# Masked cross-attention block with a gated, multi-layer feed-forward network

A Trainium2 kernel in raw Bass, and a series of changes to it. Each change is traced through the code, then its result is given.

The kernel handles 32 sequences of 128 tokens, two per tile, so there are 16 tiles. Each goes through layer norm, masked cross-attention, an output projection with a residual, and a feed-forward part made of a gate and up stage, two GELU layers and a last product. The tensor engine interleaves one tile's feed-forward products with attention work of later tiles; four one-bank PSUM tensors `F` and `G` and the four-bank `S` take its results, which the scalar and vector engines evacuate. Semaphores order the engines: `at(name, tile, k)` turns the per-tile counts in `PER` into a threshold. The feed-forward weights are loaded as 22 float32 chunks that Pool casts to float32r, counted by `chunk_cast`, and the runtime flags choose between products on the cast weights and products on the reloaded raw ones, whose loads `raw_loaded` counts.

## The inputs

The reference program's inputs, by name, type and shape:

~~~text
x: float32 [32, 128, 256]
ctx_2048: float32 [32, 128, 512]
mask_BxS2_fk1: float32 [32, 128]
L0_xattn_W_src: float32 [512, 512]
L0_xattn_b_src: float32 [512]
L0_xattn_W_tgt: float32 [256, 256]
L0_xattn_b_tgt: float32 [256]
L0_xattn_W_out: float32 [256, 512]
L0_xattn_b_out: float32 [256]
L0_ffn_w1_w: float32 [1024, 256]
L0_ffn_w1_s: float32 [1024]
L0_ffn_w2_w: float32 [1024, 256]
L0_ffn_w2_s: float32 [1024]
L0_ffn_h1_w: float32 [1024, 1024]
L0_ffn_h1_s: float32 [1024]
L0_ffn_h2_w: float32 [1024, 1024]
L0_ffn_h2_s: float32 [1024]
L0_ffn_w3_w: float32 [256, 1024]
L0_ffn_w3_s: float32 [256]
~~~

## The kernel

This version passes the check below. Parts that the changes do not touch are left out, as marked.

~~~python
import numpy as np
import concourse.bass as bass
from concourse import mybir
from contextlib import ExitStack
F32, F32R, I32 = mybir.dt.float32, mybir.dt.float32r, mybir.dt.int32
U16, BF16, F16 = mybir.dt.uint16, mybir.dt.bfloat16, mybir.dt.float16
ALU, ACT, AX = mybir.AluOpType, mybir.ActivationFunctionType, mybir.AxisListType
P = 128
B, D, DC, HID = 32, 256, 512, 1024
HEADS, DH = 8, 32
NB = 2
T = NB * P
TILES = B // NB
KD, KC, KH = D // P, DC // P, HID // P
ROWS = P // DH
SCALE = 1.0 / float(np.sqrt(DH))
EPS = 1e-5
LIFT = 2.0 ** 22
CH = 1024
CHUNKS = 2 * KD + 2 * KH + KH * D // CH
EARLY = 2 * KD
WARM = 8
PAD = 8
MASKED = -3.0e38
PER = dict(
    x_loaded=16, ctx_loaded=16, mrow_loaded=16, mcol_loaded=16,
    xn_ready=2, mask_bias_ready=1, stats1=4, veps1=1, rstd1=1, xb_ready=2, res_ready=1,
    xt_ready=2, x_written=16, xT_loaded=64, xt2_ready=2, x2_written=16, x2T_loaded=64,
    xt_done=1, k_done=2, q_done=1, v_done=1, xnT_ready=1, xnO_ready=1, kT_ready=2, qT_ready=2, vb_ready=1, v_ready=2,
    scores_done=1, masked=2, max_ready=2, negmax_ready=2, exp_ready=2, recip=2, probs_ready=2,
    pb_ready=2, p_written=16, p_loaded=64, av_done=2, upd_ready=2,
    o_done=2, x1_ready=2, stats2=4, veps2=2, rstd2=2, xn2_ready=2, x2t_done=2, x2hi_ready=2, x2_ready=2,
    gate_done=4, up_done=4, sil_ready=8, g_ready=8, mid_done=8, gelu_ready=16,
    x2f_ready=2, hi_ready=12, h_ready=12, out_done=2, scaled=1, y_ready=2, stored=16,
)
def program(nc, x, ctxT, mask_row, mask_col, wsT, wvT, wtT, woT, first_rows, second_rows, x_mask_1, w1T, w2T, h1T, h2T,
            w3T, out):
    st = ExitStack()
    with st:
        def sb(name, shape, dt=F32):
            return st.enter_context(nc.sbuf_tensor(name, shape, dt))
        def with_raw(name, k, m):
            at_byte = -(-nc.sbuf_base // 32) * 32
            rounded = sb(name, [P, k, m], F32R)
            return rounded, nc.alloc_sbuf_tensor_at(name + "_raw", [P, k, m], F32, offset=at_byte)
        W1, W1_raw = with_raw("W1", KD, HID)
        W2, W2_raw = with_raw("W2", KD, HID)
        H1, H1_raw = with_raw("H1", KH, HID)
        H2, H2_raw = with_raw("H2", KH, HID)
        W3, W3_raw = with_raw("W3", KH, D)
        WK, WV = sb("WK", [P, KC, D]), sb("WV", [P, KC, D])
        WQ, WO = sb("WQ", [P, KD, D]), sb("WO", [P, 2 * KD, D])
        NC = 2 * KD + NB + 4 * KH
# ... lines 54 to 80 left out
        p_dram = [nc.dram_tensor(f"p_dram{j}", (ROWS, P, HEADS * DH), F32, kind="Internal").ap() for j in range(NB)]
        pT = [pr[j][:].rearrange("p r c s -> p (r c s)").rearrange("p (t h b) -> p t h b", t=ROWS, h=HEADS)
              for j in range(NB)]
        x_dram = nc.dram_tensor("x_dram", (ROWS, P, KD * NB * DH), F32, kind="Internal").ap()
        x2_dram = nc.dram_tensor("x2_dram", (ROWS, P, KD * NB * DH), F32, kind="Internal").ap()
        def turned(buf):
            return buf[:].rearrange("p c t -> p (c t)").rearrange("p (a c j i) -> p a c j i", a=ROWS, c=KD, j=NB)
# ... lines 88 to 101 left out
        def cT_of(a):
            return cT_1 if isinstance(a, int) and a == 1 else cT[:]
        def x_of(a):
            return x_in_1 if isinstance(a, int) and a == 1 else x_in[:]
        def mrow_of(a):
            return mrow_1 if isinstance(a, int) and a == 1 else mrow
        F = [st.enter_context(nc.psum_tensor(f"F{i}", [P, 2, T], F32)) for i in range(2)]
        G = [st.enter_context(nc.psum_tensor(f"G{i}", [P, 2 * T], F32)) for i in range(2)]
        S = st.enter_context(nc.psum_tensor("S", [P, ROWS, NB, KD, P], F32))
        def s_bank(r):
            return S[:, r].rearrange("p j c s -> p (j c s)")
        def f_bank(i):
            return F[i][:].rearrange("p h t -> p (h t)")
# ... lines 115 to 117 left out
        def xt_bank(a):
            return f_bank(0) if isinstance(a, int) and a == 1 else G[0][:]
        def q_bank(a):
            return s_bank(1) if isinstance(a, int) and a == 1 else G[0][:]
        def k_part(a, c):
            return s_bank(c)[:, 0:T] if isinstance(a, int) and a == 0 else G[1][:, c * T:(c + 1) * T]
        def q_part(a, c):
            return f_bank(1)[:, 0:T] if isinstance(a, int) and a == 0 and c == 1 else q_bank(a)[:, c * T:(c + 1) * T]
        def v_bank(a):
            return f_bank(a) if isinstance(a, int) and a < 2 else G[1][:]
        def gate_banks(q):
            if q % 2:
                return F[0][:], F[1][:]
            return G[0][:].rearrange("p (h t) -> p h t", h=2), G[1][:].rearrange("p (h t) -> p h t", h=2)
        def mid_bank(f, q):
            if q in (6, 10) and isinstance(f, int) and (f == TILES - 1 or f in (0, TILES - 2) and q == 6):
                return G[0][:].rearrange("p (h t) -> p h t", h=2)
            return F[q % 2][:]
        def sem(name):
            return st.enter_context(nc.semaphore(name))
# ... lines 138 to 230 left out
        def at(name, tile, k):
            value = tile * PER[name] + k
            return max(value, 0) if isinstance(value, int) else value
# ... lines 234 to 239 left out
        def wait_x(engine, a):
            if isinstance(a, int) and a == 1:
                engine.wait_ge(x_loaded_1, 16)
            else:
                engine.wait_ge(x_loaded, 16 if isinstance(a, int) and a == 0 else at("x_loaded", a - 1, 16))
# ... lines 245 to 259 left out
        def high_halves(W):
            return W[:].rearrange("p k m -> p (k m)").bitcast(BF16).rearrange("p (k m two) -> p k m two", k=W.shape[1], two=2)[:, :, :, 1]
        def low_halves(n):
            return chunks[n][1].bitcast(U16).rearrange("p k (m two) -> p (k m) two", two=2)[:, :, 0]
        block = st.enter_context(nc.Block())
        @block.sync
        def _(sp):
            def load_ctx(m):
                sp.wait_ge(v_done, at("v_done", m - 1, 1))
                sp.dma_start(cT[:], ctxT[bass.ds(m, 1)].rearrange("o p n -> (o p) n")).then_inc(ctx_loaded, 16)
            def load_mask_row(m):
                last = 0 if isinstance(m, int) and m == 2 else m - 1
                sp.wait_ge(kT_ready, at("kT_ready", last, 2))
                sp.wait_ge(qT_ready, at("qT_ready", last, 2))
                sp.wait_ge(mask_bias_ready, at("mask_bias_ready", last, 1))
                sp.dma_start(mrow, mask_row[bass.ds(m, 1)].broadcast_to([P, T])).then_inc(mrow_loaded, 16)
            def load_mask_col(m):
                sp.wait_ge(v_ready, at("v_ready", m - 1, 2))
                sp.dma_start(mcol[:], mask_col[bass.ds(m, 1)].rearrange("o p n -> (o p) n")).then_inc(mcol_loaded, 16)
            def load_x(m):
                last = 0 if isinstance(m, int) and m == 2 else m - 1
                sp.wait_ge(xn_ready, at("xn_ready", last, 2))
                sp.wait_ge(xb_ready, at("xb_ready", last, 2))
                sp.dma_start(x_in[:], x[bass.ds(m, 1)].rearrange("o p n -> (o p) n")).then_inc(x_loaded, 16)
            def write_p(a, j):
                sp.wait_ge(pb_ready, at("pb_ready", a - 1, j + 1))
                sp.dma_start(p_dram[j].rearrange("s p n -> p s n"), pb[j][:]).then_inc(p_written[j], 16)
            def read_p(a, j):
                sp.wait_ge(p_written[j], at("p_written", a - 1, 16))
                for s in range(ROWS):
                    sp.dma_start(pr[j][s * DH:(s + 1) * DH].rearrange("p r c s -> p (r c s)").rearrange("p (t n) -> p t n", t=ROWS),
                                 p_dram[j][s].rearrange("(t a) n -> a t n", a=DH)).then_inc(p_loaded[j], 16)
            def turn_x(m):
# ... lines 293 to 295 left out
                sp.dma_start(x_dram.rearrange("q p n -> p q n"), xt[:].rearrange("p q c j i -> p q (c j i)")).then_inc(x_written, 16)
                sp.wait_ge(q_done, at("q_done", m - 1, 1))
                sp.wait_ge(xnO_ready, at("xnO_ready", m - 1, 1))
                sp.wait_ge(x_written, at("x_written", m - 3, 16))
                for q in range(ROWS):
# ... lines 301 to 313 left out
            def store(f):
                for j in range(NB):
                    sp.wait_ge(y_ready, at("y_ready", f, j + 1))
                    sp.dma_start(out[bass.ds(f * NB + j, 1)].rearrange("o p n -> (o p) n"),
                                 y[:, j, :]).then_inc(stored[j], 16)
# ... lines 319 to 335 left out
            def load_chunks(ns):
                for n in ns:
                    src, raw, _ = chunks[n]
                    sp.dma_start(raw, src).then_inc(chunk_loaded[n], 16)
# ... lines 340 to 354 left out
            load_chunks(range(EARLY + 5, EARLY + KH))
            sp.wait_ge(v_done, at("v_done", 0, 1))
            load_chunks(range(EARLY + KH, EARLY + KH + 2))
            sp.dma_start(cT[:], ctxT[2]).then_inc(ctx_loaded, 16)
# ... lines 359 to 364 left out
            with sp.Else():
                sp.wait_ge(chunk_cast, EARLY)
                for src, raw, _ in big[:2]:
                    sp.dma_start(raw[:], src).then_inc(raw_loaded, 16)
            load_mask_col(1)
            sp.wait_ge(flag_ready, 2)
# ... lines 371 to 373 left out
            with sp.Else():
                sp.wait_ge(chunk_cast, EARLY + KH)
                sp.wait_ge(up_done, at("up_done", 0, 4))
                sp.wait_ge(raw_loaded, 32)
                for src, raw, _ in big[:3]:
                    sp.dma_start(raw[:], src).then_inc(raw_loaded, 16)
                sp.wait_ge(chunk_cast, CHUNKS)
                for src, raw, _ in big[3:]:
                    sp.dma_start(raw[:], src).then_inc(raw_loaded, 16)
            load_mask_col(2)
            tile(0, 1, 3)
# ... lines 385 to 392 left out
        def _(pe):
            mm = nc.tensor.matmul
            def transposes_x(a):
# ... lines 396 to 400 left out
                for j in range(NB):
                    for c in range(KD):
                        ins = nc.tensor.transpose(xt_bank(a)[:, c * T + j * P:c * T + (j + 1) * P],
                                                  xn[:, j, c * P:(c + 1) * P], ident[:])
                ins.then_inc(xt_done, 1)
            def project_k_0(ks):
                for k in ks:
                    pe.wait_ge(k_step_loaded[k], 32)
                    for c in range(KD):
                        ins = mm(k_part(0, c), WK[:, k, c * P:(c + 1) * P], cT[:, k, :], start=k == 0, stop=k == KC - 1)
                        if k == KC - 1:
                            ins.then_inc(k_done, 1)
            def project_k(a, c):
                wait_ctx(pe, a)
                if isinstance(a, int) and a == 1:
                    pe.wait_ge(kT_ready, at("kT_ready", 0, 2))
                elif not isinstance(a, int) or a > 1:
                    pe.wait_ge(g_ready, at("g_ready", a - 2, KH - 2))
                for k in range(KC):
                    ins = mm(k_part(a, c), WK[:, k, c * P:(c + 1) * P], cT_of(a)[:, k, :],
                             start=k == 0, stop=k == KC - 1)
                ins.then_inc(k_done, 1)
            def project_q(a, cs=range(KD), ks=range(KD)):
                by_dma = not isinstance(a, int) or a > 2
                if by_dma:
                    pe.wait_ge(xT_loaded, at("xT_loaded", a - 3, 64))
                    pe.wait_ge(sil_ready, at("sil_ready", a - 2, KH - 2))
                else:
                    pe.wait_ge(xnT_ready, at("xnT_ready", a, 1))
                pe.wait_ge(wq_loaded, 16)
                if isinstance(a, int) and a == 1:
# ... lines 432 to 442 left out
                if cs[-1] == KD - 1 and ks[-1] == KD - 1:
                    ins.then_inc(q_done, 1)
            def project_v(a, js=range(NB)):
                pe.wait_ge(wv_loaded, 16)
                wait_ctx(pe, a)
                if isinstance(a, int) and a == 1:
                    pe.wait_ge(qT_ready, at("qT_ready", 0, 2))
                elif not isinstance(a, int) or a > 1:
                    pe.wait_ge(kT_ready, at("kT_ready", a, 2))
                for j in js:
                    for k in range(KC):
                        ins = mm(v_bank(a)[:, j * D:(j + 1) * D], cT_of(a)[:, k, j * P:(j + 1) * P], WV[:, k, :],
                                 start=k == 0, stop=k == KC - 1)
                if js[-1] == NB - 1:
                    ins.then_inc(v_done, 1)
            def scores(a):
                pe.wait_ge(masked, at("masked", a - 1, 2))
                if isinstance(a, int) and a == 1:
                    pe.wait_ge(x2_ready, at("x2_ready", 0, 2))
                    pe.wait_ge(x2f_ready, at("x2f_ready", 0, 2))
                    pe.wait_ge(qT_ready, at("qT_ready", 1, 2))
                for c in range(KD):
                    pe.wait_ge(kT_ready, at("kT_ready", a, c + 1))
                    pe.wait_ge(qT_ready, at("qT_ready", a, c + 1))
                    for j in range(NB):
                        for r in range(ROWS):
                            rows = slice(r * DH, (r + 1) * DH)
                            ins = mm(S[:, r, j, c, :], qT[rows, c, j * P:(j + 1) * P],
                                     kT[rows, c, j * P:(j + 1) * P], start=True, stop=True)
                ins.then_inc(scores_done, 1)
            def transpose_p_0(j, halves):
                for half in halves:
# ... lines 475 to 477 left out
                    else:
                        pe.wait_ge(v_ready, at("v_ready", 0, 2))
                        pe.wait_ge(ptV_ready, 1)
                        if half == 0:
# ... lines 482 to 489 left out
            def attend_0(j):
                pe.wait_ge(v_ready, at("v_ready", 0, 2))
                pe.wait_ge(ptA_ready, j + 1)
                pe.wait_ge(ptV_ready, j + 1)
# ... lines 494 to 499 left out
            def out_proj_x_0(j):
                pe.wait_ge(xnO_ready, at("xnO_ready", 0, 1))
                pe.wait_ge(wo_loaded, 16)
                if j == 0:
                    pe.wait_ge(qT_ready, at("qT_ready", 0, 2))
                else:
                    pe.wait_ge(ptA_ready, 1)
                for k in range(KD):
                    mm(o_banks[j][:, 0:D], xnO[:, k, j * P:(j + 1) * P], WO[:, k, :], start=k == 0, stop=False)
            def out_proj_u_0(j):
                pe.wait_ge(upd_ready, at("upd_ready", 0, j + 1))
                for k in range(KD):
                    ins = mm(o_banks[j][:, 0:D], upd[:, j, k, :], WO[:, KD + k, :], start=False, stop=k == KD - 1)
                ins.then_inc(o_done, 1)
            def transpose_x2_0(j):
                pe.wait_ge(xn2_ready, at("xn2_ready", 0, j + 1))
                for c in range(KD):
                    ins = nc.tensor.transpose(tail_banks[j][:, c * P:(c + 1) * P], xn2[:, j, c * P:(c + 1) * P], ident[:])
                ins.then_inc(x2t_done, 1)
            def attend(a):
                pe.wait_ge(v_ready, at("v_ready", a, 2))
                if isinstance(a, int) and a in (1, TILES - 1):
                    pe.wait_ge(gelu_ready, at("gelu_ready", a - 1, 6))
                else:
                    pe.wait_ge(qT_ready, at("qT_ready", a + 1, 2))
                for j in range(NB):
                    pe.wait_ge(p_loaded[j], at("p_loaded", a - 1, 64))
                    for c in range(KD):
                        for r in range(ROWS):
                            h = c * ROWS + r
                            to = G[0][r * DH:(r + 1) * DH, (j * KD + c) * P:(j * KD + c + 1) * P]
                            ins = mm(to.rearrange("p (t b) -> p t b", t=ROWS), v[:, j, h * DH:(h + 1) * DH],
                                     pT[j][:, :, r * KD + c, :], start=True, stop=True)
                ins.then_inc(av_done, 2)
            def out_proj(a):
                pe.wait_ge(xnO_ready, at("xnO_ready", a, 1))
                pe.wait_ge(wo_loaded, 16)
                if isinstance(a, int) and a == TILES - 1:
                    pe.wait_ge(g_ready, at("g_ready", a - 1, KH))
                else:
                    pe.wait_ge(vb_ready, at("vb_ready", a + 1, 1))
                for j in range(NB):
                    for k in range(2 * KD):
                        if j == 0 and k == KD:
                            pe.wait_ge(upd_ready, at("upd_ready", a, 2))
                        lhsT = xnO[:, k, j * P:(j + 1) * P] if k < KD else upd[:, j, k - KD, :]
                        ins = mm(G[1][:, j * D:(j + 1) * D], lhsT, WO[:, k, :], start=k == 0, stop=k == 2 * KD - 1)
                ins.then_inc(o_done, 2)
            def gate_product(bank, W, k, cols, low, first, last, general):
                if general:
                    return mm(bank, W[1][:, k, cols], (x2l if low else x2h)[:, k, :].bitcast(F32), start=first, stop=last)
                if low:
                    return mm(bank, high_halves(W[0])[:, k, cols], x2q[:, k, :], start=first, stop=last)
                return mm(bank, W[0][:, k, cols], x2h[:, k, :], start=first, stop=last)
            def part_product(bank, W, k, cols, part, first, last, general):
                if general:
                    return mm(bank, W[1][:, k, cols], part[:, k, :].bitcast(F32), start=first, stop=last)
                return mm(bank, W[0][:, k, cols], part[:, k, :], start=first, stop=last)
            def gate_group(bank, W, cols, lows, general):
                for low in lows:
                    for k in range(KD):
                        ins = gate_product(bank, W, k, cols, low, low == lows[0] and k == 0,
                                           low == lows[1] and k == KD - 1, general)
                return ins
            def gate_up(f, q, general):
                gate_bank, up_bank = gate_banks(q)
                pe.wait_ge(x2_ready, at("x2_ready", f, 2))
                if general:
                    pe.wait_ge(x2f_ready, at("x2f_ready", f, 2))
                if q == 1 and isinstance(f, int) and f == 0:
                    pe.wait_ge(xnT_ready, at("xnT_ready", 1, 1))
                elif q == 1:
                    pe.wait_ge(scaled[0], at("scaled", f - 1, 1))
                elif q > 1:
                    pe.wait_ge(sil_ready, at("sil_ready", f, 2 * q - 2))
                for h in range(2):
                    cols = slice((2 * q + h) * P, (2 * q + h + 1) * P)
                    ins = gate_group(gate_bank[:, h, :], (W1, W1_raw), cols, (h == 1, h == 0), general)
                ins.then_inc(gate_done, 1)
                if q == 0 and isinstance(f, int) and f == 0:
                    pe.wait_ge(kT_ready, at("kT_ready", 1, 2))
                elif q == 1 and isinstance(f, int) and f == 0:
                    pe.wait_ge(vb_ready, at("vb_ready", 1, 1))
                elif q == 1:
                    pe.wait_ge(scaled[1], at("scaled", f - 1, 1))
                elif q > 1:
                    pe.wait_ge(g_ready, at("g_ready", f, 2 * q - 2))
                for h in range(2):
                    cols = slice((2 * q + h) * P, (2 * q + h + 1) * P)
                    ins = gate_group(up_bank[:, h, :], (W2, W2_raw), cols, (h == 1, h == 0), general)
                ins.then_inc(up_done, 1)
            def middle_bank(f, q):
                if q == 4:
                    pe.wait_ge(sil_ready, at("sil_ready", f, KH))
                elif q == 5:
                    pe.wait_ge(g_ready, at("g_ready", f, KH))
                    if isinstance(f, int) and f == 0:
                        pe.wait_ge(vb_ready, at("vb_ready", 1, 1))
                elif q == 6 and isinstance(f, int) and f == 0:
                    pe.wait_ge(qT_ready, at("qT_ready", 2, 2))
                elif q == 6 and isinstance(f, int) and f >= TILES - 2:
                    pe.wait_ge(sil_ready, at("sil_ready", f, KH - 2))
                elif q == 7 and isinstance(f, int) and (f == 0 or f >= TILES - 2):
                    pe.wait_ge(gelu_ready, at("gelu_ready", f, 4))
                elif q == 8 and isinstance(f, int) and (f == 0 or f >= TILES - 2):
                    pe.wait_ge(gelu_ready, at("gelu_ready", f, 2))
                elif q == 10 and isinstance(f, int) and f == TILES - 1:
                    pe.wait_ge(gelu_ready, at("gelu_ready", f, 6))
                else:
                    pe.wait_ge(gelu_ready, at("gelu_ready", f, 2 * (q - 5)))
            def middle_steps(f, q, half, ks, general):
                W, hi, lo = ((H1, H1_raw), hAh, hAl) if q < 8 else ((H2, H2_raw), hBh, hBl)
                m = 2 * (q % 4) + half
                for k in ks:
                    if m == 0 and k % 2 == 0:
                        pe.wait_ge(h_ready, at("h_ready", f, q - 4 + k // 2 + 1))
                    cols = slice(m * P, (m + 1) * P)
                    part_product(mid_bank(f, q)[:, half, :], W, k, cols, hi, k == 0, False, general)
                    ins = part_product(mid_bank(f, q)[:, half, :], W, k, cols, lo, False, k == KH - 1, general)
                if half and ks[-1] == KH - 1:
                    ins.then_inc(mid_done, 1)
            def middle(f, q, half, general):
                if half == 0 and q == 4 and isinstance(f, int) and f == 0:
                    pe.wait_ge(chunk_cast, EARLY + KH)
                if half == 0:
                    middle_bank(f, q)
                middle_steps(f, q, half, range(KH), general)
            def second_layer_steps(ks, general):
                if ks[0] == 0:
                    if general:
                        pe.wait_ge(raw_loaded, 112)
                    middle_bank(0, 8)
                for k in ks:
                    pe.wait_ge(chunk_cast, EARLY + KH + k + 1)
                    middle_steps(0, 8, 0, (k,), general)
            def middle_three(f, q, general):
                three = (q, q + 1, q + 2)
                for ks in (range(4), (4, 5), (6, 7)):
                    for i in three:
                        if ks[0] == 0:
                            middle_bank(f, i)
                        middle_steps(f, i, 0, ks, general)
                for i in three:
                    middle_steps(f, i, 1, range(KH), general)
            def ffn_out(f, general):
                if isinstance(f, int) and f == 0:
                    pe.wait_ge(chunk_cast, CHUNKS)
                order = ((0, range(6)), (1, range(6)), (0, (6, 7)), (1, (6, 7)))
                if isinstance(f, int) and f == TILES - 1:
                    order = ((0, range(6)), (1, range(4)), (0, (6, 7)), (1, range(4, KH)))
                for j, ks in order:
                    if ks[0] == 0:
                        pe.wait_ge(gelu_ready, at("gelu_ready", f, 14 + 2 * j))
                    for k in ks:
                        if j == 0 and k % 2 == 0:
                            pe.wait_ge(h_ready, at("h_ready", f, 8 + k // 2 + 1))
                        for q, h in enumerate((hAh, hAl)):
# ... lines 657 to 659 left out
                                ins = mm(F[j][:, 0, :], lhsT.bitcast(F32), W3_raw[:, k, :], start=first, stop=last)
                            else:
                                ins = mm(F[j][:, 0, :], lhsT, W3[:, k, :], start=first, stop=last)
                    if ks[-1] == KH - 1:
                        ins.then_inc(out_done, 1)
            def gates_part(f, a, n, general):
                first = isinstance(f, int) and f == 0
                for q in range(4):
                    gate_up(f, q, general)
                    if first and q == 0:
                        scores(1)
                if n is not None:
                    if first:
                        transposes_x(2)
                    project_k(n, 0)
                    project_k(n, 1)
                    project_q(n)
                    project_v(n)
            def middle_part(f, a, n, general):
                first_scores = isinstance(f, int) and f in (0, TILES - 3)
                ends = isinstance(f, int) and f >= TILES - 2
                begun = isinstance(f, int) and f == 0
                for q in range(4, 12):
                    if q == 8 and begun:
                        second_layer_steps(range(KH // 2), general)
                    if q == 8 and first_scores:
                        scores(n)
                    if q == 8 and a is not None:
                        attend(a)
                    if q == 8 and n is not None and not first_scores:
                        scores(n)
                    if q == 8 and a is not None:
                        out_proj(a)
                    if ends and q < 7 or a is None and q in (8, 9, 10):
                        if q % 4 == 0:
                            middle_three(f, q, general)
                    elif q == 8 and begun:
                        second_layer_steps(range(KH // 2, KH), general)
                        middle(f, q, 1, general)
                    else:
                        for half in range(2):
                            middle(f, q, half, general)
                ffn_out(f, general)
            def first_attention():
                project_v(1, [0])
                transpose_p_0(0, (0, 1))
                out_proj_x_0(0)
                transpose_p_0(1, (0,))
                attend_0(0)
                transpose_p_0(1, (1,))
                out_proj_u_0(0)
                out_proj_x_0(1)
                attend_0(1)
                transposes_x(1)
                out_proj_u_0(1)
                project_v(1, [1])
                transpose_x2_0(0)
                project_q(1, [0], [0])
                transpose_x2_0(1)
                project_q(1, [0], [1])
# ... lines 720 to 745 left out
            early_exact = pe.value_load(flag[0:1, 0:1], min_val=0, max_val=1)
            with pe.If(early_exact):
                pe.wait_ge(chunk_cast, EARLY)
                gates_part(0, 1, 2, False)
                pe.wait_ge(flag_ready, 2)
                all_exact = pe.value_load(flag[0:1, 1:2], min_val=0, max_val=1)
                with pe.If(all_exact):
                    tiles(False)
                with pe.Else():
                    pe.wait_ge(raw_loaded, 80)
                    tiles(True)
            with pe.Else():
                pe.wait_ge(raw_loaded, 32)
                gates_part(0, 1, 2, True)
                pe.wait_ge(raw_loaded, 80)
                tiles(True)
        @block.scalar
        def _(act):
            fn = nc.scalar.activation
            def silu(f, q):
                gate_bank, _ = gate_banks(q)
                if q == 0 and isinstance(f, int) and f == 0:
                    act.wait_ge(gscols_ready, 1)
                for p in (2 * q, 2 * q + 1):
                    if not isinstance(f, int):
                        act.wait_ge(g_ready, at("g_ready", f, max(p - 3, 0)))
                    act.wait_ge(gate_done, at("gate_done", f, q + 1))
                    if isinstance(f, int) and (f or p > 3):
                        act.wait_ge(g_ready, at("g_ready", f, max(p - 3, 0)))
                    fn(sil[:, p % 4, :], gate_bank[:, p % 2, :], ACT.Silu, scale=gscols[:, p:p + 1]).then_inc(sil_ready, 1)
            def gelu(f, q):
                act.wait_ge(h_ready, at("h_ready", f, q - 1))
                act.wait_ge(mid_done, at("mid_done", f, q - 3))
                for m in (0, 1):
                    col = KH + 2 * q + m
                    fn(g[:, q % 2, m, :], mid_bank(f, q)[:, m, :], ACT.Gelu,
                       scale=scols[:, col:col + 1]).then_inc(gelu_ready, 1)
            def copy_xnT(a):
                act.wait_ge(xt_done, at("xt_done", a, 1))
                act.wait_ge(q_done, at("q_done", a - 1, 1))
                act.wait_ge(xnO_ready, at("xnO_ready", a - 1, 1))
                fn(xnT[:].rearrange("p c t -> p (c t)"), xt_bank(a), ACT.Copy).then_inc(xnT_ready, 1)
            def keep_xnT(a):
                if isinstance(a, int) and a < 3:
                    act.wait_ge(xnT_ready, at("xnT_ready", a, 1))
                else:
                    act.wait_ge(xT_loaded, at("xT_loaded", a - 3, 64))
                act.wait_ge(o_done, at("o_done", a - 1, 2))
                if isinstance(a, int) and a < 3:
                    fn(xnO[:], xnT[:], ACT.Copy).then_inc(xnO_ready, 1)
                else:
                    for k in range(KD):
                        ins = fn(xnO[:, k, :].rearrange("p (j a i) -> p a j i", j=NB, a=ROWS), turned(xnT)[:, :, k], ACT.Copy)
                    ins.then_inc(xnO_ready, 1)
            def exps(a, j):
                act.wait_ge(negmax_ready, at("negmax_ready", a, j + 1))
# ... lines 802 to 820 left out
            def scale_v(a):
                act.wait_ge(vb_ready, at("vb_ready", a, 1))
                act.wait_ge(mcol_loaded, at("mcol_loaded", a - 1, 16))
                act.wait_ge(av_done, at("av_done", a - 1, 2))
                for j in range(NB):
                    fn(v[:, j, :], vb[:, j, :], ACT.Copy, scale=mcol[:, j:j + 1]).then_inc(v_ready, 1)
            def copy_pT_0(j):
                act.wait_ge(pt_done, 2 * j + 1)
                fn(pr[j][:, :, 0, :], p_banks[j][0].rearrange("p (r t) -> p r t", r=ROWS), ACT.Copy).then_inc(ptA_ready, 1)
            def copy_upd_0(j):
                act.wait_ge(av_done, at("av_done", 0, j + 1))
                fn(upd[:, j].rearrange("p c t -> p (c t)"), tail_banks[j][:, 0:KD * P], ACT.Copy).then_inc(upd_ready, 1)
            def x2_hi_0(j):
                act.wait_ge(x2t_done, at("x2t_done", 0, j + 1))
                fn(x2h[:, :, j * P:(j + 1) * P], tail_banks[j][:, 0:KD * P].rearrange("p (c t) -> p c t", c=KD),
                   ACT.Copy).then_inc(x2hi_ready, 1)
            def copy_upd(a):
                act.wait_ge(av_done, at("av_done", a, 2))
                act.wait_ge(o_done, at("o_done", a - 1, 2))
                fn(upd[:].rearrange("p j c t -> p (j c t)"), G[0][:], ACT.Copy).then_inc(upd_ready, 2)
            def x2_hi(a):
                act.wait_ge(x2T_loaded, at("x2T_loaded", a - 1, 64))
                act.wait_ge(up_done, at("up_done", a - 1, 4))
                for k in range(KD):
                    fn(x2h[:, k, :].rearrange("p (j a i) -> p a j i", j=NB, a=ROWS), x2T[:, :, k], ACT.Copy).then_inc(x2hi_ready, 1)
# ... lines 846 to 900 left out
            act.wait_ge(firsts_loaded, 16)
            fn(gscols[:], scols[:, 0:2 * KH], ACT.Copy, scale=1.0 / LIFT).then_inc(gscols_ready, 1)
            x2_hi_0(0)
            x2_hi_0(1)
# ... lines 905 to 912 left out
        def _(dve):
            V = nc.vector
            def keep_residual(f):
                dve.wait_ge(x1_ready, at("x1_ready", f, 2))
                dve.wait_ge(y_ready, at("y_ready", f - 1, 2))
                V.tensor_copy(res[:], x1[:]).then_inc(res_ready, 1)
# ... lines 919 to 928 left out
            def ln1_apply(a):
                dve.wait_ge(rstd1, at("rstd1", a, 1))
                if isinstance(a, int) and a < 4:
                    dve.wait_ge(xt_done, at("xt_done", a - 1, 1))
                else:
                    dve.wait_ge(xt_ready, at("xt_ready", a - 4, 2))
# ... lines 935 to 937 left out
            def mask_bias(a):
                wait_mrow(dve, a)
                V.tensor_scalar(mbias[:], mrow_of(a), 0.0, MASKED, ALU.is_equal, ALU.mult).then_inc(mask_bias_ready, 1)
            def bias_mask_k(a, cs=range(KD)):
                wait_mrow(dve, a)
                dve.wait_ge(scores_done, at("scores_done", a - 1, 1))
                dve.wait_ge(k_done, at("k_done", a, 2))
                for c in cs:
                    V.scalar_tensor_tensor(kT[:, c, :], k_part(a, c), bcols[:, c:c + 1],
                                           mrow_of(a), ALU.add, ALU.mult).then_inc(kT_ready, 1)
            def bias_mask_q(a):
                wait_mrow(dve, a)
                dve.wait_ge(scores_done, at("scores_done", a - 1, 1))
                for c in range(KD):
                    if c == 0 and isinstance(a, int) and a == 0:
                        dve.wait_ge(q_first_done, 1)
                    else:
                        dve.wait_ge(q_done, at("q_done", a, 1))
                    V.scalar_tensor_tensor(qT[:, c, :], q_part(a, c), bcols[:, KD + c:KD + c + 1],
                                           mrow_of(a), ALU.add, ALU.mult).then_inc(qT_ready, 1)
            def bias_v(a):
                dve.wait_ge(v_done, at("v_done", a, 1))
                dve.wait_ge(v_ready, at("v_ready", a - 1, 2))
                dve.wait_ge(firsts_loaded, 16)
                V.tensor_tensor(vb[:], v_bank(a).rearrange("p (j n) -> p j n", j=NB),
                                    bv_bc.unsqueeze(1).broadcast_to([P, NB, D]), ALU.add).then_inc(vb_ready, 1)
            def bias_v_0():
                dve.wait_ge(v_done, at("v_done", 0, 1))
                dve.wait_ge(bv_masked, 1)
                dve.wait_ge(vb_ready, at("vb_ready", 0, 1))
                for j in range(NB):
                    V.scalar_tensor_tensor(v[:, j, :], v_bank(0)[:, j * D:(j + 1) * D], mcol_0[:, j:j + 1], vb[:, j, :],
                                           ALU.mult, ALU.add).then_inc(v_ready, 1)
            def mask_scores(a, j):
                dve.wait_ge(scores_done, at("scores_done", a, 1))
# ... lines 973 to 983 left out
            def normalise(a, j):
# ... lines 985 to 988 left out
                V.tensor_tensor(p8, p8, rden[:, j, :].unsqueeze(2).broadcast_to([P, HEADS, P]),
                                ALU.mult).then_inc(probs_ready, 1)
            def mask_max_0(j, half):
                rows, heads = slice(2 * half, 2 * half + 2), slice(half * HEADS // 2, (half + 1) * HEADS // 2)
                dve.wait_ge(scores_done, at("scores_done", 0, 1))
# ... lines 994 to 1013 left out
                else:
                    ins.then_inc(first_negmax, 1)
            def normalise_0(half):
                heads = slice(half * HEADS // 2, (half + 1) * HEADS // 2)
                if half:
# ... lines 1019 to 1026 left out
                ins = V.tensor_tensor(p4, p4, rden[:, 1, heads].unsqueeze(2).broadcast_to([P, HEADS // 2, P]), ALU.mult)
                ins.then_inc(probs_ready if half else first_probs, 1)
            def copy_pT_0(j):
                dve.wait_ge(pt_done, 2 * j + 2)
                V.tensor_copy(pr[j][:, :, 1, :], p_banks[j][1].rearrange("p (r t) -> p r t", r=ROWS)).then_inc(ptV_ready, 1)
# ... lines 1032 to 1048 left out
            def ln2_apply_0(j):
                dve.wait_ge(rstd2, at("rstd2", 0, j + 1))
                V.tensor_scalar(xn2[:, j, :], x1[:, j, :], mv2[:, j, 0:1], rs2[:, j:j + 1],
                                ALU.subtract, ALU.mult).then_inc(xn2_ready, 1)
# ... lines 1053 to 1106 left out
            def gate_times_up(f, q):
                _, up_bank = gate_banks(q)
                dve.wait_ge(up_done, at("up_done", f, q + 1))
                if q == 0 and isinstance(f, int) and f == 0:
                    dve.wait_ge(gscols_ready, 1)
                dve.wait_ge(h_ready, at("h_ready", f, max(q - 1, 0)))
                for p in (2 * q, 2 * q + 1):
# ... lines 1114 to 1140 left out
            def add_residual(f, j):
                dve.wait_ge(scaled[j], at("scaled", f, 1))
                V.tensor_tensor(y[:, j, :], y[:, j, :], res[:, j, :], ALU.add).then_inc(y_ready, 1)
            def count_low_bits(i, last):
                dve.wait_ge(act_looked, sum(n < last for n in on_act))
                dve.wait_ge(pool_looked, sum(n < last for n in on_pool))
                V.tensor_reduce(low_most[:, i:i + 1], low_bits[:, 0:last], AX.X, ALU.max).then_inc(counted, 1)
            def raise_flag(i):
                dve.wait_ge(low_summed, i + 1)
                V.tensor_scalar(flag[:, i:i + 1], most[:, i:i + 1], 0.0, 1.0, ALU.is_equal, ALU.mult).then_inc(flag_ready, 1)
# ... lines 1151 to 1270 left out
        def _(pool):
            Gp = nc.gpsimd
            def inverse_std1(a):
                pool.wait_ge(veps1, at("veps1", a, 1))
                Gp.tensor_tensor(rs1[:], ve1[:], neg_half[:], ALU.pow).then_inc(rstd1, 1)
            def add_bias(a):
                wait_x(pool, a)
                pool.wait_ge(x1_ready, at("x1_ready", a - 1, 2))
                pool.wait_ge(seconds_loaded, 16)
                for j in range(NB):
                    Gp.tensor_tensor(xb[:, j, :], x_of(a)[:, j, :], bo_bc, ALU.add).then_inc(xb_ready, 1)
            def inverse_std2(a):
                pool.wait_ge(veps2, at("veps2", a, 2))
                Gp.tensor_tensor(rs2[:], ve2[:], neg_half[:], ALU.pow).then_inc(rstd2, 2)
            def inverse_std2_0(j):
                pool.wait_ge(veps2, at("veps2", 0, j + 1))
                Gp.tensor_tensor(rs2[:, j:j + 1], ve2[:, j:j + 1], neg_half[:, 0:1], ALU.pow).then_inc(rstd2, 1)
            def sum_low_bits(i):
                pool.wait_ge(counted, i + 1)
                Gp.tensor_reduce(most[:, i:i + 1], low_most[:, i:i + 1], AX.C, ALU.max).then_inc(low_summed, 1)
            def mask_bv():
                pool.wait_ge(firsts_loaded, 16)
                Gp.tensor_scalar(vb[:, 0, :], bv_bc, mcol_0[:, 0:1], None, ALU.mult).then_inc(bv_masked, 1)
                Gp.tensor_scalar(vb[:, 1, :], bv_bc, mcol_0[:, 1:2], None, ALU.mult).then_inc(vb_ready, 1)
            def look(n):
                pool.wait_ge(chunk_loaded[n], 16)
                Gp.tensor_reduce(low_bits[0:1, n:n + 1], low_halves(n), AX.XYZWC, ALU.max).then_inc(pool_looked, 1)
            def cast(n):
                _, raw, W = chunks[n]
                for ns, looked in ((on_act, act_looked), (on_pool, pool_looked)):
                    if n in ns:
                        pool.wait_ge(looked, ns.index(n) + 1)
                Gp.tensor_copy(W, raw).then_inc(chunk_cast, 1)
            def tile(a, n, m):
                inverse_std2(a)
# ... lines 1306 to 1345 left out
            for n in range(EARLY + KH, CHUNKS - 2):
                if n % 2 == 0:
                    pool.wait_ge(h_ready, at("h_ready", 0, 5 + (n - EARLY - KH) // 2))
                cast(n)
            for n in range(CHUNKS - 2, CHUNKS):
# ... lines 1351 to 1356 left out
def kernel(x, ctx_2048, mask_BxS2_fk1, L0_xattn_W_src, L0_xattn_b_src, L0_xattn_W_tgt, L0_xattn_b_tgt,
# ... lines 1358 to 1361 left out
    A = np.asarray
    def by_chunk(w):
        w = A(w).T
        return w.reshape(w.shape[0] // P, P, w.shape[1]).transpose(1, 0, 2)
    def columns(*vs):
        return np.concatenate([A(v).reshape(-1, P).T for v in vs], axis=1)
    def rows(v):
        return np.broadcast_to(A(v).reshape(1, -1), (P, A(v).size))
# ... lines 1370 to 1386 left out
    ins = [nc.dram_tensor(n, a.shape, mybir.dt.from_np(a.dtype), kind="ExternalInput").ap() for n, a in arrays.items()]
    out = nc.dram_tensor("out", (B, P, D), F32, kind="ExternalOutput").ap()
# ... lines 1389 to 1392 left out
~~~

## The check

Each version is built for the chip and then run in the instruction-level simulator with its race detector on. The run must end, and the outputs must be finite and agree with the reference within bounds. A version can fail by a data race (a PSUM bank conflict among them), a semaphore race, a deadlock, NaN or inf, wrong values, a read of memory that it has not written, or a refusal by the build. The simulator fills memory that was never written with NaN and refuses most reads of bytes that still belong to an earlier tile.

## Change 1, to the kernel above

~~~diff
--- before.py
+++ after.py
@@ -555,11 +555,10 @@
                 if general:
                     return mm(bank, W[1][:, k, cols], part[:, k, :].bitcast(F32), start=first, stop=last)
                 return mm(bank, W[0][:, k, cols], part[:, k, :], start=first, stop=last)
-            def gate_group(bank, W, cols, lows, general):
-                for low in lows:
-                    for k in range(KD):
-                        ins = gate_product(bank, W, k, cols, low, low == lows[0] and k == 0,
-                                           low == lows[1] and k == KD - 1, general)
+            def gate_group(bank, W, cols, general):
+                for k in range(KD):
+                    gate_product(bank, W, k, cols, False, k == 0, False, general)
+                    ins = gate_product(bank, W, k, cols, True, False, k == KD - 1, general)
                 return ins
             def gate_up(f, q, general):
                 gate_bank, up_bank = gate_banks(q)
@@ -574,7 +573,7 @@
                     pe.wait_ge(sil_ready, at("sil_ready", f, 2 * q - 2))
                 for h in range(2):
                     cols = slice((2 * q + h) * P, (2 * q + h + 1) * P)
-                    ins = gate_group(gate_bank[:, h, :], (W1, W1_raw), cols, (h == 1, h == 0), general)
+                    ins = gate_group(gate_bank[:, h, :], (W1, W1_raw), cols, general)
                 ins.then_inc(gate_done, 1)
                 if q == 0 and isinstance(f, int) and f == 0:
                     pe.wait_ge(kT_ready, at("kT_ready", 1, 2))
@@ -586,7 +585,7 @@
                     pe.wait_ge(g_ready, at("g_ready", f, 2 * q - 2))
                 for h in range(2):
                     cols = slice((2 * q + h) * P, (2 * q + h + 1) * P)
-                    ins = gate_group(up_bank[:, h, :], (W2, W2_raw), cols, (h == 1, h == 0), general)
+                    ins = gate_group(up_bank[:, h, :], (W2, W2_raw), cols, general)
                 ins.then_inc(up_done, 1)
             def middle_bank(f, q):
                 if q == 4:
@@ -619,19 +618,13 @@
                 if half and ks[-1] == KH - 1:
                     ins.then_inc(mid_done, 1)
             def middle(f, q, half, general):
-                if half == 0 and q == 4 and isinstance(f, int) and f == 0:
-                    pe.wait_ge(chunk_cast, EARLY + KH)
+                if half == 0 and q in (4, 8) and isinstance(f, int) and f == 0:
+                    pe.wait_ge(chunk_cast, EARLY + (q // 4) * KH)
+                    if q == 8 and general:
+                        pe.wait_ge(raw_loaded, 112)
                 if half == 0:
                     middle_bank(f, q)
                 middle_steps(f, q, half, range(KH), general)
-            def second_layer_steps(ks, general):
-                if ks[0] == 0:
-                    if general:
-                        pe.wait_ge(raw_loaded, 112)
-                    middle_bank(0, 8)
-                for k in ks:
-                    pe.wait_ge(chunk_cast, EARLY + KH + k + 1)
-                    middle_steps(0, 8, 0, (k,), general)
             def middle_three(f, q, general):
                 three = (q, q + 1, q + 2)
                 for ks in (range(4), (4, 5), (6, 7)):
@@ -678,10 +671,7 @@
             def middle_part(f, a, n, general):
                 first_scores = isinstance(f, int) and f in (0, TILES - 3)
                 ends = isinstance(f, int) and f >= TILES - 2
-                begun = isinstance(f, int) and f == 0
                 for q in range(4, 12):
-                    if q == 8 and begun:
-                        second_layer_steps(range(KH // 2), general)
                     if q == 8 and first_scores:
                         scores(n)
                     if q == 8 and a is not None:
@@ -693,9 +683,6 @@
                     if ends and q < 7 or a is None and q in (8, 9, 10):
                         if q % 4 == 0:
                             middle_three(f, q, general)
-                    elif q == 8 and begun:
-                        second_layer_steps(range(KH // 2, KH), general)
-                        middle(f, q, 1, general)
                     else:
                         for half in range(2):
                             middle(f, q, half, general)
~~~

The change makes `gate_group` issue the high and low products of each `k` together, and replaces `second_layer_steps` by waits in `middle` at `q == 8`. Two things are to be checked: whether each `gate_group` accumulation starts only on its first product and stops only on its last, and whether `chunk_cast` can reach `EARLY + 2 * KH` without tensor-engine work placed behind that wait.

`KD` is 2, so `gate_group` now emits four products: high and low for `k` 0, then high and low for `k` 1. `k == 0` is passed as `first` on the high product alone, and `k == KD - 1` as `last` on the low product alone; `gate_product` forwards them as `start` and `stop`. The first product starts, the fourth stops, and the `h` 0 group is closed before `h` 1 starts in the same bank.

At `q == 8` the threshold is 4 + 2 * 8 = 20, which covers Pool's casts of `n` 12 to 19. Pool holds `n` 12, 14, 16 and 18 for `h_ready` 5 to 8. Those counts belong to the first layer's outputs, whose products at `q` 4 to 7 the tensor engine issues earlier.

The kernel above also waits for 20, at `k` 7 of `second_layer_steps`, after the same `scores`, `attend` and `out_proj`. The `half` 0 products now placed behind the wait increment nothing, since `mid_done` needs `half`. The wait for `raw_loaded` 112 moves later, behind `scores(n)`, so it holds back less.

Verdict: it passes the check.

Result: the version passed the check.

## Change 2, to the kernel above

~~~diff
--- before.py
+++ after.py
@@ -678,10 +678,7 @@
             def middle_part(f, a, n, general):
                 first_scores = isinstance(f, int) and f in (0, TILES - 3)
                 ends = isinstance(f, int) and f >= TILES - 2
-                begun = isinstance(f, int) and f == 0
                 for q in range(4, 12):
-                    if q == 8 and begun:
-                        second_layer_steps(range(KH // 2), general)
                     if q == 8 and first_scores:
                         scores(n)
                     if q == 8 and a is not None:
@@ -693,9 +690,6 @@
                     if ends and q < 7 or a is None and q in (8, 9, 10):
                         if q % 4 == 0:
                             middle_three(f, q, general)
-                    elif q == 8 and begun:
-                        second_layer_steps(range(KH // 2, KH), general)
-                        middle(f, q, 1, general)
                     else:
                         for half in range(2):
                             middle(f, q, half, general)
@@ -764,8 +758,6 @@
             fn = nc.scalar.activation
             def silu(f, q):
                 gate_bank, _ = gate_banks(q)
-                if q == 0 and isinstance(f, int) and f == 0:
-                    act.wait_ge(gscols_ready, 1)
                 for p in (2 * q, 2 * q + 1):
                     if not isinstance(f, int):
                         act.wait_ge(g_ready, at("g_ready", f, max(p - 3, 0)))
~~~

The change sends the first tile's `q == 8` step through the ordinary `middle` calls instead of `second_layer_steps`, and drops the `gscols_ready` wait from `silu`. Two things are to be checked: whether the scalar engine's read of `gscols` in `silu` is ordered after its own write of it, and whether the first reads of `H2` or `H2_raw` are ordered after their casts or loads.

`gscols` is written by `fn(gscols[:], scols[:, 0:2 * KH], ACT.Copy, scale=1.0 / LIFT)` and read in `silu` as `scale`, both on ScalarE. `x2_hi_0(0)` and `x2_hi_0(1)` directly follow the write.

For `H2`, Pool's loop at `n` 12 waits for `h_ready` 5, casts, and raises `chunk_cast` from 12 to 13. `second_layer_steps` asked for that 13 as `EARLY + KH + k + 1` with `k` 0. The first tile now enters `middle` at `q == 8`, where the `chunk_cast` wait applies only to `q == 4` and asks for 12. `middle_bank` asks for `gelu_ready` 2, and `middle_steps` for `h_ready` 8 - 4 + 0 + 1 = 5.

The fifth `h_ready` increment thus releases both the cast into `H2` and the product reading it, and the product waits for no count that the cast raises. Under `general` the wait for `raw_loaded` 112 is lost too, but that fault sits in the branches that call `tiles(True)`, which `tiles(False)` never enters.

Verdict: it fails with a data race.

Result: the version failed with a data race.

~~~text
RaceCondition: Single-core race (core 0)
READ(H2) without proper synchronization with prior op WRITE(H2) which is Pool instruction #37, but this READ is only synchronized with Pool instructions through #36.
Prior Instruction I-9239 :  PL TensorCopy wait:S[pool_looked]>=2 out=[dt.float32r@H2_set:[[8192, 128], [1, 1024]]] in=[dt.float32@H2_raw_52_set:[[8192, 128], [1, 1024]]]  update:S[chunk_cast]++1
Current Instruction I-894 :  PE Matmult wait:S[h_ready]>=5 out=[dt.float32@F0_set:[[512, 128], [1, 256]]] in=[dt.float32r@hBh_set:[[2048, 128], [1, 256]], dt.float32r@H2_set:[[8192, 128], [1, 128]]] start_tensor_calc=True stop_tensor_calc=False tile_size=(128, 128) tile_position=(0, 0) 
~~~

## Change 3, on top of change 1

~~~diff
--- before.py
+++ after.py
@@ -618,10 +618,8 @@
                 if half and ks[-1] == KH - 1:
                     ins.then_inc(mid_done, 1)
             def middle(f, q, half, general):
-                if half == 0 and q in (4, 8) and isinstance(f, int) and f == 0:
-                    pe.wait_ge(chunk_cast, EARLY + (q // 4) * KH)
-                    if q == 8 and general:
-                        pe.wait_ge(raw_loaded, 112)
+                if half == 0 and q == 4 and isinstance(f, int) and f == 0:
+                    pe.wait_ge(chunk_cast, EARLY + KH)
                 if half == 0:
                     middle_bank(f, q)
                 middle_steps(f, q, half, range(KH), general)
~~~

The change removes the `q == 8` waits on `chunk_cast` and `raw_loaded` from `middle`, leaving only the first tile's wait at `q == 4`. Two things are to be checked: whether the first tile's reads of `H2` at `q == 8` are ordered after the Pool casts that write it, and whether its reads of `H2_raw` under `general` are ordered after the load that fills it.

Pool writes `H2` in `for n in range(EARLY + KH, CHUNKS - 2)`, `n` 12 to 19, one `chunk_cast` increment per cast, taking the count from 12 to 20. At `n` 12 it first waits for `at("h_ready", 0, 5)`, which is 5. The version it starts from held the first tile's `q == 8` until `chunk_cast` 20; now `middle` asks only for `EARLY + KH` = 12, at `q == 4`.

What stands in `middle` before the first `H2` product is `gelu_ready` 2 from `middle_bank` and, for `k` 0 in `middle_steps`, `h_ready` 8 - 4 + 0 + 1 = 5. Cast 12 and that product are therefore released by the same `h_ready` count, on two engines. The cast's only signal is `chunk_cast` 13, and neither wait asks for it, so the read of `H2` races with the write.

Under `general`, `tiles(True)` stands behind `raw_loaded` 80, while the loads of `big[3:]` are issued after `chunk_cast` 22 and carry the count to 112. The read of `H2_raw` is unordered as well, but on the branches that call `tiles(True)`; `tiles(False)` meets the `H2` race alone.

Verdict: it fails with a data race.

Result: the version failed with a data race.

~~~text
RaceCondition: Single-core race (core 0)
READ(H2) without proper synchronization with prior op WRITE(H2) which is Pool instruction #37, but this READ is only synchronized with Pool instructions through #36.
Prior Instruction I-9240 :  PL TensorCopy wait:S[pool_looked]>=2 out=[dt.float32r@H2_set:[[8192, 128], [1, 1024]]] in=[dt.float32@H2_raw_52_set:[[8192, 128], [1, 1024]]]  update:S[chunk_cast]++1
Current Instruction I-894 :  PE Matmult wait:S[h_ready]>=5 out=[dt.float32@F0_set:[[512, 128], [1, 256]]] in=[dt.float32r@hBh_set:[[2048, 128], [1, 256]], dt.float32r@H2_set:[[8192, 128], [1, 128]]] start_tensor_calc=True stop_tensor_calc=False tile_size=(128, 128) tile_position=(0, 0) 
~~~
